# Filler matmuls on the tensor engine at three waiting points (end of the first neighbour sum, start of the third, inside the GRU gates)

A Trainium2 kernel in raw Bass, reviewed for correctness before it was run.

## The reference

~~~python
import numpy as np
import jax
import jax.numpy as jnp
def _softmax(x, axis=-1):
    return jax.nn.softmax(x, axis=axis)
def _gelu(x):
    return jax.nn.gelu(x, approximate=True)
def _silu(x):
    return jax.nn.silu(x)
def _sigmoid(x):
    return jax.nn.sigmoid(x)
def _layernorm(x, axis=-1, eps=1e-05):
    m = jnp.mean(x, axis=axis, keepdims=True)
    v = jnp.var(x, axis=axis, keepdims=True)
    return (x - m) / jnp.sqrt(v + eps)
def _scatter_add(tgt, idx, src, axis=0):
    return tgt.at[idx].add(src)
def _segment_sum(src, seg, n):
    return jax.ops.segment_sum(src, seg, n)
kernel_name = 'mk_gnn_resnorm_d4_gnn_r32_e90716'
def setup_inputs(seed: int=0):
    np.random.seed(seed)
    _w = jnp.asarray
    def _rec_inputs():
        import jax
        import jax.numpy as jnp
        _gk = jax.random.key(seed)
        x = -0.000202 + 1 * jax.random.normal(jax.random.fold_in(_gk, 1), (3125, 128), jnp.float32)
        _s = jax.random.randint(jax.random.fold_in(_gk, 2), (50000,), 0, 3125, jnp.int32)
        _d = jax.random.randint(jax.random.fold_in(_gk, 3), (50000,), 0, 3125, jnp.int32)
        _loop = jnp.arange(3125, dtype=jnp.int32)
        src = jnp.concatenate([_s, _d, _loop])
        dst = jnp.concatenate([_d, _s, _loop])
        _o = jnp.argsort(dst, stable=True)
        src = src[_o]
        dst = dst[_o]
        edge_attr_64 = 0.000189758 + 1.00013 * jax.random.normal(jax.random.fold_in(_gk, 13), (103125, 64), jnp.float32)
        return (x, src, dst, edge_attr_64)
    x, src, dst, edge_attr_64 = _rec_inputs()
    def _L0_gnn_setup():
        import jax, jax.numpy as jnp
        import numpy as np
        N, D, H, E = (50000, 128, 128, 25000)
        def _gcn_layer(x, W, b, row, col, norm, n):
            h = x @ W
            msg = h[row] * norm[:, None]
            out = jax.ops.segment_sum(msg, col, num_segments=n)
            return out + b
        key = jax.random.key(seed)
        k1, k2, k3, k4 = jax.random.split(key, 4)
        x = jax.random.normal(k1, (N, D), dtype=jnp.float32)
        edge_index = jax.random.randint(k2, (2, E), 0, N, dtype=jnp.int64)
        g1 = (6.0 / (D + H)) ** 0.5
        g2 = (6.0 / (H + H)) ** 0.5
        W1 = jax.random.uniform(k3, (D, H), jnp.float32, -g1, g1)
        W2 = jax.random.uniform(k4, (H, H), jnp.float32, -g2, g2)
        b1 = jnp.zeros((H,), jnp.float32)
        b2 = jnp.zeros((H,), jnp.float32)
        return {'x': x, 'W1': W1, 'b1': b1, 'W2': W2, 'b2': b2, 'edge_index': edge_index}
    _L0_gnn_all = _L0_gnn_setup()
    _L0_gnn_in = {k: v for k, v in _L0_gnn_all.items() if k in ('W1', 'b1', 'W2', 'b2')}
    del _L0_gnn_all
    def _L1_gnn_setup():
        import jax, jax.numpy as jnp
        import numpy as np
        NUM_STEPS = 1
        def _seg_mean(vals, idx, num_nodes):
            s = jax.ops.segment_sum(vals, idx, num_segments=num_nodes)
            cnt = jax.ops.segment_sum(jnp.ones((vals.shape[0],), vals.dtype), idx, num_segments=num_nodes)
            return s / jnp.maximum(cnt, 1.0)[:, None]
        def _gru_cell(a, h, w_ih, w_hh, b_ih, b_hh):
            gi = a @ w_ih.T + b_ih
            gh = h @ w_hh.T + b_hh
            H = h.shape[1]
            i_r, i_z, i_n = (gi[:, :H], gi[:, H:2 * H], gi[:, 2 * H:])
            h_r, h_z, h_n = (gh[:, :H], gh[:, H:2 * H], gh[:, 2 * H:])
            r = jax.nn.sigmoid(i_r + h_r)
            z = jax.nn.sigmoid(i_z + h_z)
            n = jnp.tanh(i_n + r * h_n)
            return (1.0 - z) * n + z * h
        key = jax.random.key(seed)
        ks = jax.random.split(key, 8)
        N, E, H = (3125, 20000, 128)
        sc = 1.0 / np.sqrt(H)
        feat = jax.random.normal(ks[0], (N, H), jnp.float32)
        src = jax.random.randint(ks[1], (E,), 0, N, jnp.int32)
        dst = jax.random.randint(ks[2], (E,), 0, N, jnp.int32)
        W_in = jax.random.normal(ks[3], (H, H), jnp.float32) * sc
        W_out = jax.random.normal(ks[4], (H, H), jnp.float32) * sc
        w_ih = jax.random.normal(ks[5], (3 * H, 2 * H), jnp.float32) * sc
        w_hh = jax.random.normal(ks[6], (3 * H, H), jnp.float32) * sc
        return {'feat': feat, 'src': src, 'dst': dst, 'W_in': W_in, 'b_in': jnp.zeros((H,), jnp.float32), 'W_out': W_out, 'b_out': jnp.zeros((H,), jnp.float32), 'w_ih': w_ih, 'w_hh': w_hh, 'b_ih': jnp.zeros((3 * H,), jnp.float32), 'b_hh': jnp.zeros((3 * H,), jnp.float32)}
    _L1_gnn_all = _L1_gnn_setup()
    _L1_gnn_in = {k: v for k, v in _L1_gnn_all.items() if k in ('W_in', 'b_in', 'W_out', 'b_out', 'w_ih', 'w_hh', 'b_ih', 'b_hh')}
    del _L1_gnn_all
    def _L2_gnn_setup():
        import jax, jax.numpy as jnp
        import numpy as np
        N_NODES = 50000
        N_EDGES = 25000
        N_GRAPHS = 64
        NEG_SLOPE = 0.01
        def leaky_relu(x):
            return jnp.where(x >= 0, x, NEG_SLOPE * x)
        key = jax.random.key(seed)
        ks = jax.random.split(key, 10)
        x = jax.random.normal(ks[0], (N_NODES, 128), dtype=jnp.float32)
        edge_index = jax.random.randint(ks[1], (2, N_EDGES), 0, N_NODES, dtype=jnp.int64)
        edge_attr = jax.random.normal(ks[2], (N_EDGES, 64), dtype=jnp.float32)
        u = jax.random.normal(ks[3], (N_GRAPHS, 64), dtype=jnp.float32)
        batch = jnp.sort(jax.random.randint(ks[4], (N_NODES,), 0, N_GRAPHS, dtype=jnp.int64))
        s1 = 1.0 / np.sqrt(256)
        w1 = jax.random.uniform(ks[5], (256, 256), jnp.float32, -s1, s1)
        b1 = jnp.zeros((256,), jnp.float32)
        w2 = jax.random.uniform(ks[6], (256, 256), jnp.float32, -s1, s1)
        b2 = jnp.zeros((256,), jnp.float32)
        w3 = jax.random.uniform(ks[7], (256, 128), jnp.float32, -s1, s1)
        b3 = jnp.zeros((128,), jnp.float32)
        return {'x': x, 'edge_index': edge_index, 'edge_attr': edge_attr, 'u': u, 'batch': batch, 'w1': w1, 'b1': b1, 'w2': w2, 'b2': b2, 'w3': w3, 'b3': b3}
    _L2_gnn_all = _L2_gnn_setup()
    _L2_gnn_in = {k: v for k, v in _L2_gnn_all.items() if k in ('u', 'w1', 'b1', 'w2', 'b2', 'w3', 'b3')}
    del _L2_gnn_all
    def _L3_gnn_setup():
        import jax, jax.numpy as jnp
        import numpy as np
        N, E = (50000, 25000)
        D_IN, D_H, D_OUT = (128, 256, 128)
        key = jax.random.key(seed)
        ks = jax.random.split(key, 10)
        x = jax.random.normal(ks[0], (N, D_IN), dtype=jnp.float32)
        src = jax.random.randint(ks[1], (E,), 0, N, dtype=jnp.int32)
        dst = jax.random.randint(ks[2], (E,), 0, N, dtype=jnp.int32)
        def w(k, fi, fo):
            return jax.random.normal(k, (fi, fo), dtype=jnp.float32) / np.sqrt(fi).astype(np.float32)
        return {'x': x, 'src': src, 'dst': dst, 'Ws0': w(ks[3], D_IN, D_H), 'Wn0': w(ks[4], D_IN, D_H), 'b0': jnp.zeros((D_H,), jnp.float32), 'Ws1': w(ks[5], D_H, D_OUT), 'Wn1': w(ks[6], D_H, D_OUT), 'b1': jnp.zeros((D_OUT,), jnp.float32)}
    _L3_gnn_all = _L3_gnn_setup()
    _L3_gnn_in = {k: v for k, v in _L3_gnn_all.items() if k in ('Ws0', 'Wn0', 'b0', 'Ws1', 'Wn1', 'b1')}
    del _L3_gnn_all
    return {'x': x, 'src': src, 'dst': dst, 'edge_attr_64': edge_attr_64, 'L0_gnn_W1': _L0_gnn_in['W1'], 'L0_gnn_b1': _L0_gnn_in['b1'], 'L0_gnn_W2': _L0_gnn_in['W2'], 'L0_gnn_b2': _L0_gnn_in['b2'], 'L1_gnn_W_in': _L1_gnn_in['W_in'], 'L1_gnn_b_in': _L1_gnn_in['b_in'], 'L1_gnn_W_out': _L1_gnn_in['W_out'], 'L1_gnn_b_out': _L1_gnn_in['b_out'], 'L1_gnn_w_ih': _L1_gnn_in['w_ih'], 'L1_gnn_w_hh': _L1_gnn_in['w_hh'], 'L1_gnn_b_ih': _L1_gnn_in['b_ih'], 'L1_gnn_b_hh': _L1_gnn_in['b_hh'], 'L2_gnn_u': _L2_gnn_in['u'], 'L2_gnn_w1': _L2_gnn_in['w1'], 'L2_gnn_b1': _L2_gnn_in['b1'], 'L2_gnn_w2': _L2_gnn_in['w2'], 'L2_gnn_b2': _L2_gnn_in['b2'], 'L2_gnn_w3': _L2_gnn_in['w3'], 'L2_gnn_b3': _L2_gnn_in['b3'], 'L3_gnn_Ws0': _L3_gnn_in['Ws0'], 'L3_gnn_Wn0': _L3_gnn_in['Wn0'], 'L3_gnn_b0': _L3_gnn_in['b0'], 'L3_gnn_Ws1': _L3_gnn_in['Ws1'], 'L3_gnn_Wn1': _L3_gnn_in['Wn1'], 'L3_gnn_b1': _L3_gnn_in['b1']}
def reference(x, src, dst, edge_attr_64, L0_gnn_W1, L0_gnn_b1, L0_gnn_W2, L0_gnn_b2, L1_gnn_W_in, L1_gnn_b_in, L1_gnn_W_out, L1_gnn_b_out, L1_gnn_w_ih, L1_gnn_w_hh, L1_gnn_b_ih, L1_gnn_b_hh, L2_gnn_u, L2_gnn_w1, L2_gnn_b1, L2_gnn_w2, L2_gnn_b2, L2_gnn_w3, L2_gnn_b3, L3_gnn_Ws0, L3_gnn_Wn0, L3_gnn_b0, L3_gnn_Ws1, L3_gnn_Wn1, L3_gnn_b1):
    import jax
    import jax.numpy as jnp
    def _L0_gnn_ref(x, W1, b1, W2, b2, edge_index):
        import jax, jax.numpy as jnp
        import numpy as np
        N, D, H, E = (50000, 128, 128, 25000)
        def _gcn_layer(x, W, b, row, col, norm, n):
            h = x @ W
            msg = h[row] * norm[:, None]
            out = jax.ops.segment_sum(msg, col, num_segments=n)
            return out + b
        n = x.shape[0]
        loop = jnp.arange(n, dtype=edge_index.dtype)
        row = jnp.concatenate([edge_index[0], loop])
        col = jnp.concatenate([edge_index[1], loop])
        deg = jax.ops.segment_sum(jnp.ones_like(col, dtype=x.dtype), col, num_segments=n)
        dis = jnp.where(deg > 0, jax.lax.rsqrt(jnp.maximum(deg, 1.0)), 0.0)
        norm = dis[row] * dis[col]
        h = jax.nn.relu(_gcn_layer(x, W1, b1, row, col, norm, n))
        return _gcn_layer(h, W2, b2, row, col, norm, n)
    def _L1_gnn_ref(feat, src, dst, W_in, b_in, W_out, b_out, w_ih, w_hh, b_ih, b_hh):
        import jax, jax.numpy as jnp
        import numpy as np
        NUM_STEPS = 1
        def _seg_mean(vals, idx, num_nodes):
            s = jax.ops.segment_sum(vals, idx, num_segments=num_nodes)
            cnt = jax.ops.segment_sum(jnp.ones((vals.shape[0],), vals.dtype), idx, num_segments=num_nodes)
            return s / jnp.maximum(cnt, 1.0)[:, None]
        def _gru_cell(a, h, w_ih, w_hh, b_ih, b_hh):
            gi = a @ w_ih.T + b_ih
            gh = h @ w_hh.T + b_hh
            H = h.shape[1]
            i_r, i_z, i_n = (gi[:, :H], gi[:, H:2 * H], gi[:, 2 * H:])
            h_r, h_z, h_n = (gh[:, :H], gh[:, H:2 * H], gh[:, 2 * H:])
            r = jax.nn.sigmoid(i_r + h_r)
            z = jax.nn.sigmoid(i_z + h_z)
            n = jnp.tanh(i_n + r * h_n)
            return (1.0 - z) * n + z * h
        N = feat.shape[0]
        h = feat
        for _ in range(NUM_STEPS):
            feat_in = h @ W_in.T + b_in
            feat_out = h @ W_out.T + b_out
            a_in = _seg_mean(feat_in[src], dst, N)
            a_out = _seg_mean(feat_out[dst], src, N)
            a = jnp.concatenate((a_in, a_out), axis=1)
            h = _gru_cell(a, h, w_ih, w_hh, b_ih, b_hh)
        return h
    def _L2_gnn_ref(x, edge_index, edge_attr, u, batch, w1, b1, w2, b2, w3, b3):
        import jax, jax.numpy as jnp
        import numpy as np
        N_NODES = 50000
        N_EDGES = 25000
        N_GRAPHS = 64
        NEG_SLOPE = 0.01
        def leaky_relu(x):
            return jnp.where(x >= 0, x, NEG_SLOPE * x)
        col = edge_index[1]
        agg = jax.ops.segment_sum(edge_attr, col, num_segments=x.shape[0])
        h = jnp.concatenate([x, agg, u[batch]], axis=1)
        h = leaky_relu(h @ w1 + b1)
        h = leaky_relu(h @ w2 + b2)
        return h @ w3 + b3
    def _L3_gnn_ref(x, src, dst, Ws0, Wn0, b0, Ws1, Wn1, b1):
        import jax, jax.numpy as jnp
        import numpy as np
        N, E = (50000, 25000)
        D_IN, D_H, D_OUT = (128, 256, 128)
        n = x.shape[0]
        deg = jax.ops.segment_sum(jnp.ones_like(dst, dtype=x.dtype), dst, num_segments=n)
        inv_deg = (1.0 / jnp.maximum(deg, 1.0))[:, None]
        def sage_conv(h, Ws, Wn, b):
            agg = jax.ops.segment_sum(h[src], dst, num_segments=n) * inv_deg
            return h @ Ws + agg @ Wn + b
        h = jax.nn.relu(sage_conv(x, Ws0, Wn0, b0))
        out = sage_conv(h, Ws1, Wn1, b1)
        return out
    edge_index = jnp.stack([src, dst])
    batch0 = jnp.zeros((3125,), jnp.int32)
    x = _layernorm(x + _L0_gnn_ref(x, L0_gnn_W1, L0_gnn_b1, L0_gnn_W2, L0_gnn_b2, edge_index), axis=-1)
    x = _layernorm(x + _L1_gnn_ref(x, src, dst, L1_gnn_W_in, L1_gnn_b_in, L1_gnn_W_out, L1_gnn_b_out, L1_gnn_w_ih, L1_gnn_w_hh, L1_gnn_b_ih, L1_gnn_b_hh), axis=-1)
    x = _layernorm(x + _L2_gnn_ref(x, edge_index, edge_attr_64, L2_gnn_u, batch0, L2_gnn_w1, L2_gnn_b1, L2_gnn_w2, L2_gnn_b2, L2_gnn_w3, L2_gnn_b3), axis=-1)
    x = _layernorm(x + _L3_gnn_ref(x, src, dst, L3_gnn_Ws0, L3_gnn_Wn0, L3_gnn_b0, L3_gnn_Ws1, L3_gnn_Wn1, L3_gnn_b1), axis=-1)
    return x
_drawn_inputs = setup_inputs
def setup_inputs(seed=0):
    import zlib
    import numpy as np
    out = dict(_drawn_inputs(seed))
    spreads = {'L0_gnn_b1': (0.0, 0.1),
     'L0_gnn_b2': (0.0, 0.1),
     'L1_gnn_b_in': (0.0, 0.313),
     'L1_gnn_b_out': (0.0, 0.1),
     'L1_gnn_b_ih': (0.0, 0.1),
     'L1_gnn_b_hh': (0.0, 0.415),
     'L2_gnn_b1': (0.0, 0.535),
     'L2_gnn_b2': (0.0, 0.1),
     'L2_gnn_b3': (0.0, 0.1),
     'L3_gnn_b0': (0.0, 0.1),
     'L3_gnn_b1': (0.0, 0.1)}
    factors = {}
    for name, (base, spread) in spreads.items():
        noise = np.random.default_rng([zlib.crc32(name.encode()), seed]).standard_normal(out[name].shape)
        drawn = base * np.exp(spread * noise) if base else spread * noise
        out[name] = jnp.asarray(drawn.astype(out[name].dtype))
    for name, factor in factors.items():
        out[name] = (out[name] * factor).astype(out[name].dtype)
    return out
~~~

## The kernel before

This version passed the check below.

Parts that the change does not touch are left out, as marked.

~~~python
from contextlib import ExitStack
import concourse.bass as bass
from concourse import mybir
F32 = mybir.dt.float32
F32R = mybir.dt.float32r
BF16 = mybir.dt.bfloat16
FP16 = mybir.dt.float16
U8 = mybir.dt.uint8
I32 = mybir.dt.int32
ALU = mybir.AluOpType
ACT = mybir.ActivationFunctionType
AX = mybir.AxisListType
N = 3125
E = 103125
D = 128
DE = 64
LO, HI = 125, 25
BW = 5
NBK = N // BW
BK = BW * HI
GB = 20
NGP = -(-NBK // GB)
UNITS = [(g, i, n) for g in range(NGP) for i, n in ((0, 4), (4, 4), (8, 4), (12, 4), (16, 4)) if g * GB + i + n <= NBK] + [(NGP - 1, 4, 1)]
NU = len(UNITS)
UB = 5
QL = 126
NQ = 5
Q_AT = (0, QL, 2 * QL, 3 * QL, NBK + 1 - QL)
SLOTS = 256
PARTS_KEY = ((0, 0), (0, 1), (0, 2), (0, 3), (0, 4), (1, 2), (1, 3), (1, 4))
NK = len(PARTS_KEY)
EW = 25
NE = N // EW
TE = 8
ECAP = TE * 128
EB = 4
RE = 2 * EB
RD = 3 * EB
EPP = E // LO
GE = 33
NG = E // GE
GP = EPP // GE
CH = 392
NC = 8
NP = CH * NC
SETS = ((0, 6), (6, 4), (10, 6), (16, 3), (19, 6))
SET_D, SET_A = 6, 4
PAIRS = HI // 2
PAIRED = 2 * PAIRS * LO
SENT = PAIRS - 1
NS = NBK + 1
INDEX_BANKS = ((0, QL), (QL, NS))
EPS = 1e-5
FOLDED_AT = 4 * (DE + 1)
X_FROM = 36
X_EVERY = 2
X_STEPS = 17
assert LO * HI == N and HI % 2 == 1 and PAIRED + LO == N and EPP * LO == E and GP * GE == EPP and NBK * BW == N and Q_AT[3] + QL >= Q_AT[4] and Q_AT[4] % 2 == 0 and QL % 2 == 0 and NE * EW == N and NGP * EB - 3 == NE
def gnn_program(nc, x, src, dst, edge_attr, p, out):
    with ExitStack() as ctx:
        def sb(name, shape, dt):
            return ctx.enter_context(nc.sbuf_tensor(name, shape, dt))
        def sem(name):
            return ctx.enter_context(nc.semaphore(name))
        counts_all = sb("counts", [D, HI, NP], U8)
        counts = counts_all[:LO, :, :]
        xT = sb("xT", [D, NP], F32)
        eaT = sb("eaT", [D, NP], F32)
        rowb = sb("rowb", [D, NP], F32)
        wa = sb("wa", [D, HI * D], F32)
        wb = sb("wb", [D, HI * D], F32)
        with ExitStack() as first_part:
            early = first_part.enter_context(nc.sbuf_tensor("early", [D, 2 * HI * D + 2 * NP], F32))
        f_hi_all = sb("f_hi", [D, HI, D], F32R)
        f_lo_all = sb("f_lo", [D, HI, D], F32R)
        with ExitStack() as second_part:
            gate_more = second_part.enter_context(nc.sbuf_tensor("gate_more", [D, 4, CH], F32))
        stage_all = sb("stage", [D, 2 * NP], F32R)
        f_hi, f_lo, stage = f_hi_all[:LO, :, :], f_lo_all[:LO, :, :], stage_all[:LO, :]
        ident = sb("ident", [128, 128], F32)
        ident_bf = sb("ident_bf", [128, 128], BF16)
        ident_h = sb("ident_h", [128, 128], FP16)
        mean_w = sb("mean_w", [D, 1], F32)
        cols = sb("cols", [D, 32], F32)
        wl1 = sb("wl1", [D, 12 * D], F32)
        wl3 = sb("wl3", [D, 8 * D], F32)
        n_small = wl1[:LO, 192:336]
        tmp = sb("tmp", [D, 4, CH], F32)
        dis_col = sb("dis_col", [LO, HI], F32)
        in_inv = sb("in_inv", [LO, HI], F32)
        small = sb("small", [D, 16], F32)
        ones_bf = small[:, 11:12].bitcast(BF16)[:, 0:1]
        g_rows_r = sb("g_rows_r", [LO, 2 * D], F32R)[:, :]
        dis_tmp = tmp[:LO, 3, 0:HI]
        dis_rest = tmp[:LO, 3, 32:32 + HI]
        dis_part = tmp[:LO, 3, 64:64 + 3 * HI].bitcast(BF16)[:, 0:3 * HI].rearrange("p (k h) -> p k h", k=3)
        tmp_row = tmp[:LO, :, :].rearrange("p a b -> p (a b)")
        unlike_junk = tmp_row[:, 0:500].bitcast(U8)
        unlike = tmp_row[:, 600:640]
        corner = tmp_row[:, 640:640 + LO]
        bank = [ctx.enter_context(nc.psum_tensor(f"bank{i}", [128, 512], F32)) for i in range(8)]
        feat_d = nc.dram_tensor("feat_d", [N, 2 * D], F32).ap()
        deg_d = nc.dram_tensor("deg_d", [NP], F32).ap()
        gate_w_d = nc.dram_tensor("gate_w_d", [D, 6 * D], F32).ap()
        free = counts[:, :, :].rearrange("p a b -> p (a b)")
        before = free[:, 0:GP * NS * 2].bitcast(BF16).rearrange("p (g b) -> p g b", g=GP)
        at_free = GP * NS * 2 + 700
        block_no = free[:, at_free:at_free + NS * 2].bitcast(FP16)
        last_dst = free[:, at_free + 2000:at_free + 2000 + GP * 4].bitcast(F32)
        unsorted = free[:, at_free + 4000:at_free + 4000 + EPP * 4].bitcast(F32)
        dst_i = free[:, at_free + 8000:at_free + 8000 + EPP * 4].bitcast(I32)
        dst_next = free[:, at_free + 12000:at_free + 12000 + EPP * 4].bitcast(I32)
        free_all = counts_all[:, :, :].rearrange("p a b -> p (a b)")
        picked = free_all[:QL, at_free + 20000:at_free + 20000 + NQ * QL * 4].bitcast(F32)
        first_edge = free_all[:QL, at_free + 23000:at_free + 23000 + NQ * 4].bitcast(F32)
        lists_i = wa[:QL, 0:NQ * 2 * SLOTS].bitcast(I32)
        list_at = 1800
        half_i = eaT[:QL, list_at - 2 * SLOTS:list_at - SLOTS].bitcast(I32)
        src_odd = eaT[:QL, list_at - SLOTS:list_at]
        hi_i = eaT[:QL, list_at:list_at + SLOTS].bitcast(I32)
        dst_25 = eaT[:QL, list_at + SLOTS:list_at + 2 * SLOTS]
        list_bf = eaT[:QL, list_at + 2 * SLOTS:list_at + 4 * SLOTS].bitcast(BF16).rearrange("p (q k s) -> p q k s", q=2, k=2)
        edge_at = list_at + 4 * SLOTS
        starts_f = eaT[0:1, edge_at:edge_at + NE + 1]
        ends_f = eaT[0:1, edge_at + 128:edge_at + 128 + NE + 1]
        spans = ends_f
        early_bf = early[:, :].bitcast(BF16)
        tmp_f = tmp[:, :, :].rearrange("p a b -> p (a b)")
        nl, nk = GB * 128 * 2, GB * NK * HI
        oh_lo = [early_bf[:, r * nl:(r + 1) * nl].rearrange("p (b l j) -> p b l j", l=128, j=2) for r in range(2)]
        oh_key = [early_bf[:, 2 * nl + r * nk:2 * nl + (r + 1) * nk].rearrange("p (b m k j) -> p b m k j", m=NK, k=HI, j=2) for r in range(2)]
        key_list = early_bf[:, 2 * nl + 2 * nk:2 * nl + 2 * nk + (NBK + 1) * NK].rearrange("p (b m j) -> p b m j", m=NK, j=2)
        last_at = NGP * GB - GB
        key_last = wl3[:, 810:816].bitcast(BF16).rearrange("p (b m j) -> p b m j", m=2, j=2)
        nh = EB * TE * EW
        nd = nh + 8
        oh_dst_row = [rowb[:, r * nd:(r + 1) * nd] for r in range(2)]
        oh_dst = [a[:, 0:nh].rearrange("p (j w) -> p j w", w=EW) for a in oh_dst_row]
        fold = wl3[:, 256:288]
        apart = wl3[:, 288:288 + 2 * EB * (DE + 1)].rearrange("p (r k f) -> p r k f", r=2, k=EB)
        lo_list = tmp_f[:, 0:NBK + 1].bitcast(BF16).rearrange("p (b j) -> p b j", j=2)
        at = [NBK + 1]
        def carve(n):
            at[0] += n
            return tmp_f[:, at[0] - n:at[0]]
        iota_l = carve(128).bitcast(BF16).rearrange("p (l j) -> p l j", j=2)
        iota_w = wl1[:, 400:400 + EB * TE * EW].rearrange("p (j w) -> p j w", w=EW)
        dst_e = carve(RD * TE).bitcast(I32).rearrange("p (r j) -> p r j", r=RD)
        starts_i = carve(NE + 1)[0:1, :].bitcast(I32)
        key_base = carve(NQ)
        past_block = carve(NQ)
        past_two = carve(NQ)
        oh_last = carve(3 * 2 * HI).bitcast(BF16).rearrange("p (b m k j) -> p b m k j", m=2, k=HI, j=2)
        crowded = carve(NQ)
        list_idx = carve(NQ).bitcast(I32)
        one_bf = wb[:, 6 * TE * DE:6 * TE * DE + 1].bitcast(BF16)[:, 0:1]
        upper = [a[:, :].bitcast(BF16).rearrange("p (w h) -> p w h", h=2) for a in oh_dst_row]
        ea_in = [a[:, r * TE * DE:(r + 1) * TE * DE].rearrange("p (j f) -> p j f", j=TE)
                 for a, n in ((wb, 6), (rowb[:, 2 * nd:], RE - 6)) for r in range(n)]
        w_order = [f"wih{i}" for i in range(6)] + [f"whh{i}" for i in range(3)]
        wt = {n: wl1[:, (i + 3) * D:(i + 4) * D] for i, n in enumerate(w_order)}
        gate_w = wl1[:, 3 * D:9 * D]
# ... lines 163 to 174 left out
        BIAS_AT, PARTS = 96, 3
# ... lines 176 to 184 left out
        C_BR, C_BZ, C_EPS = 19, 20, 21
        C_BN, C_BF, FOLD_AT = 28, 29, 400
        C_BIN, C_BOUT, C_MIN, C_MOUT, C_MID, C_LOW = 22, 23, 24, 25, 26, 27
# ... lines 188 to 252 left out
        ALIKE = [(h, g, min(8, PAIRS - g), r) for h in range(PAIRS) for g in range(h, PAIRS, 8) for r in range(2)]
        ALIKE += [(h, None, min(8, PAIRS - h), 0) for h in range(0, PAIRS, 8)]
        ALIKE.sort(key=lambda a: -a[2])
        ALIKE = [a for j in range(NC) for a in (ALIKE[j], ALIKE[-1 - j])] + ALIKE[NC:-NC]
        LOOKS = {(0, c): (2 * c, 2 * c + 1) for c in range(NC)}
# ... lines 258 to 264 left out
        GROUPS = [(g, min(4, HI - g)) for g in range(0, HI, 4)]
        NGR = len(GROUPS)
        NORM_BANK = ((2, 3, 4, 5, 6, 7, 2), (4, 5, 6, 4, 5, 6, 5), (5, 6, 7, 5, 6, 7, 2), (4, 5, 6, 7, 4, 5, 6))
        BACK_BANK = ((4, 5, 6, 7, 4, 5, 6), (7, 7, 7, 7, 7, 7, 7), (4, 5, 6, 7, 4, 5, 6))
        PARTS_OF = ((0, 3, 5, NGR), (0, 3, 5, NGR), (0, 3, 5, NGR), (0, 3, 5, NGR))
        ACT_SCALES = ((0, 1, 2, 3, 4, 5), (0, 1, 2), (3, 4), (0, 1, 2, 3, 4, 6))
# ... lines 271 to 323 left out
        R_TILES = NC + 1 + 5
        R_SUMS = R_TILES + 8 + NC
        R_NODES = R_SUMS + 2 * NC + NGR
# ... lines 327 to 336 left out
        GENERAL = (("attr", dst), (src, dst), (src, dst), (src, dst), ("ones", src), (dst, src), (src, dst), (src, dst))
        ODD = (4, 5)
# ... lines 339 to 509 left out
        def _(pool):
            nc.gpsimd.iota(block_no, pattern=[[1, NS]], base=0, channel_multiplier=0,
                           allow_small_or_imprecise_dtypes=True).then_inc(s["const_made"], 1)
            nc.gpsimd.memset(ident[:, :], 0.0).then_inc(s["pool_w"], 1)
            nc.gpsimd.memset(ident_bf[:, :], 0.0).then_inc(s["pool_w"], 1)
            nc.gpsimd.memset(ident_h[:, :], 0.0).then_inc(s["pool_w"], 1)
            pool.wait_ge(s["pool_w"], 3)
            for m in (ident, ident_bf, ident_h):
                nc.gpsimd.affine_select(out=m[:, :], in_=m[:, :], compare_op=ALU.not_equal, fill=1.0, base=0,
                                        pattern=[[-1, 128]], channel_multiplier=1).then_inc(s["const_made"], 1)
# ... lines 520 to 857 left out
        def _(dve):
# ... lines 859 to 867 left out
            def list_starts(q):
                b, at_q = (0, 0) if q == 0 else (1, Q_AT[q] - QL)
                nc.vector.scalar_tensor_tensor(picked[:, q * QL:(q + 1) * QL], bank[b][:QL, at_q:at_q + QL], float(GE), ident[:QL, :QL],
                                               ALU.mult, ALU.mult, accum_out=first_edge[:, q:q + 1]).then_inc(s["dve_w"], 1)
                dve.wait_ge(s["dve_w"], landed.next())
# ... lines 873 to 916 left out
            dve.wait_ge(s["slots_clean"], 1)
            nc.vector.tensor_reduce(fold, ident[:, :].rearrange("p (c w) -> p w c", c=4), AX.X, ALU.add)
            make_lists(0)
            dve.wait_ge(s["before_summed"], 2)
# ... lines 921 to 1034 left out
            for m, a in ((C_MIN, BIAS_AT), (C_MOUT, BIAS_AT + PARTS)):
                nc.vector.tensor_reduce(cols[:, m:m + 1], ident[:, a:a + PARTS], AX.X, ALU.add)
            nc.vector.tensor_reduce(cols[:, C_MID:C_MID + 1], ident[:, BIAS_AT:BIAS_AT + 2 * PARTS].rearrange("p (k n) -> p k n", k=2)[:, :, 1:3], AX.XY, ALU.add)
            nc.vector.tensor_reduce(cols[:, C_LOW:C_LOW + 1], ident[:, BIAS_AT + 2:BIAS_AT + 2 * PARTS:PARTS], AX.X, ALU.add).then_inc(s["masks_made"], 1)
            dve.wait_ge(s["bias_kept"], 1)
            dve.wait_ge(s["masks_made"], 1)
# ... lines 1041 to 1444 left out
        def _(pe):
# ... lines 1446 to 1470 left out
            def x_turned(i):
# ... lines 1472 to 1477 left out
                for h in range(n):
                    last = nc.tensor.transpose(bank[7][:, h * LO:(h + 1) * LO], xn[:, g + h, :], ident[:LO, :LO])
                last.then_inc(s["xt_made"], 1)
            def x_times_w(i):
# ... lines 1482 to 1490 left out
                r = g % 2
                pe.wait_ge(s["lo_hot"], g + 1)
                pe.wait_ge(s["key_hot"], g + 1)
                for u, (ug, i, n) in enumerate(UNITS):
                    if ug != g:
                        continue
                    if u >= UB:
                        pe.wait_ge(s["unit_kept"], u - UB + 1)
                    for b in range(n):
                        keys = oh_key[r][:, (i + b) // 2, :, :, (i + b) % 2].rearrange("p m k -> p (m k)")
                        mm(bank[u % UB][:, b * BK:(b + 1) * BK], oh_lo[r][:, i + b, :, 0], keys[:, 0:BK], start=True, stop=False)
                        if g == NGP - 1:
                            mm(bank[u % UB][:, b * BK:b * BK + 2 * HI], oh_lo[r][:, i + b, :, 1],
                               oh_last[:, (i + b) // 2, :, :, (i + b) % 2].rearrange("p m k -> p (m k)"), start=False, stop=False)
                        last = mm(bank[u % UB][:, b * BK + 2 * HI:(b + 1) * BK], oh_lo[r][:, i + b, :, 1], keys[:, BK:NK * HI], start=False, stop=True)
                    last.then_inc(s["unit_made"], 1)
                if 1 <= g + 1 < NQ:
                    transpose_lists(g + 1)
                pe.wait_ge(s["dst_hot"], g + 1)
                if g >= 2:
                    pe.wait_ge(s["ea_kept"], g - 1)
                pe.wait_ge(ea_ready[r], 16 * edges_of_side(g))
                for k, e in enumerate(edge_blocks(g)):
                    for j in range(TE):
                        quad = 32 * (j % 4)
                        at = (k * TE + j) * EW
                        mm(bank[5 + r][quad:quad + 32, k * (DE + 1):k * (DE + 1) + DE], oh_dst_row[r][:, at:at + 32], ea_in[e % RE][:, j, :], start=(j < 4), stop=(j >= 4))
                    for j in range(TE):
                        quad = 32 * (j % 4)
                        at = (k * TE + j) * EW
                        last = mm(bank[5 + r][quad:quad + 32, k * (DE + 1) + DE:(k + 1) * (DE + 1)], upper[r][:, at:at + 32, 1], one_bf, start=(j < 4), stop=(j >= 4))
                    last.then_inc(s["ea_made"], 1)
                if g:
                    fold_quads(g - 1)
                if 0 <= g - X_STEPS < 2 * NGR:
                    (x_turned, x_times_w)[(g - X_STEPS) % 2]((g - X_STEPS) // 2)
            fold_quads(NGP - 1)
            pe.wait_ge(s["ea_kept"], NGP)
            for h in range(2 * SENT, HI):
                last = mm(bank[7][:LO, h:h + 1], eaT[DE:DE + 1, tile_nodes(h)], ident[DE:DE + 1, DE:DE + 1], start=True, stop=True)
            last.then_inc(s["deg_turned"], 1)
            pe.wait_ge(s["unit_kept"], NU)
            pe.nop().then_inc(s["g_used"], 1)
            pe.nop().then_inc(s["o_used"], 1)
            pe.wait_ge(s["flag_part"], 2)
            mm(bank[3][0:1, 0:1], g_any[:QL, :], mean_w[:QL, 0:1], start=True, stop=True).then_inc(s["flag_made"], 1)
            taken = flag_of(pe)
            general_products(pe, 0, taken, [("xt_kept", NGR)])
            pe.wait_ge(s["raw_in"], 64)
            for g in range(3):
                n = 4 if g < 2 else 1
                for i in range(n):
                    last = nc.tensor.transpose(bank[g][:, i * D:(i + 1) * D], raw[:, 2 + 4 * g + i, :], ident[:, :])
                last.then_inc(s["raw_t"], 1)
            pe.wait_ge(s["raw_kept"], 3)
            pe.wait_ge(s["bias_w_made"], 1)
            for g in range(3):
                for k in range(2):
                    mm(bank[1][:, FOLD_AT + g:FOLD_AT + g + 1], wt[f"wih{2 * g + k}"], cols[:, C_BIN + k:C_BIN + k + 1], start=(k == 0), stop=(k == 1))
            for i in range(6):
                last = mm(bank[i // 4][:, i % 4 * D:(i % 4 + 1) * D], raw[:, i % 2, :], wt[f"wih{i}"], start=True, stop=True)
                if i in (3, 5):
                    last.then_inc(s["fold_made"], 1)
            for g in range(3):
                for k in range(2):
                    last = mm(bank[2][:, g * D:(g + 1) * D], bias_w[:, k, :], wt[f"wih{2 * g + k}"], start=(k == 0), stop=(k == 1))
            last.then_inc(s["fold_made"], 1)
            def sum_chunk(q, t, h, between=None, looking=False, middle=None):
                for u, (first, n) in enumerate(SETS):
                    if u % 2 == 0:
                        m = h * 3 + u // 2
                        pe.wait_ge(s["set_d_ready"], t * 6 + (24 * q + m + 1))
                    else:
                        m = h * 2 + u // 2
                        pe.wait_ge(s["set_a_ready"], t * 4 + (16 * q + m + 1))
                    if h == 0:
                        pe.wait_ge(s["f_lo_made"], q * NGR + (first + n - 1) // 4 + 1)
                    if u == 0:
                        wait_bank(q, t, h)
                    if u == 2 and looking:
                        if (q, t * 2 + h) == (2, 1):
                            wait_scaled(pe, 0, 6)
                            wait_scaled(pe, 0, 1)
                        for j in looks(q, t * 2 + h):
                            turned(j)
                    if u == 2 and middle is not None:
                        middle(t * 2 + h)
                    if u == 3 and between is not None:
                        between(t * 2 + h)
                    rhs = set_buffer(u, m)
                    for k in range(n):
                        mm(bank[h][:, 0:CH], f_hi[:, first + k, :], rhs[:, k, :], start=(first + k == 0), stop=False)
                        last = mm(bank[h][:, 0:CH], f_lo[:, first + k, :], rhs[:, k, :], start=False, stop=(first + k == HI - 1))
                    last.then_inc(s["set_a_used"] if u % 2 else s["set_d_used"], 1)
            def turned(j):
                h, g, n, r = ALIKE[j]
                if j >= 2:
                    pe.wait_ge(s["unlike_made"], j - 1)
                if look_bank(j) is bank[7] and look_bank(j - 1) is bank[7]:
                    pe.wait_ge(s["unlike_made"], j)
                for i in range(n):
                    of = words[:, HI - 1, (h + i) * LO:(h + i + 1) * LO] if g is None else words[:, 2 * (g + i) + r, h * LO:(h + 1) * LO]
                    last = nc.tensor.transpose(look_bank(j)[:, :].bitcast(FP16)[:LO, i * 126:i * 126 + LO], of, ident_h[:LO, :LO])
                last.then_inc(s["unlike_t"], 1)
            def neighbour_sum(q):
                with pe.Fori(0, NC // 2) as t:
                    for h in range(2):
                        sum_chunk(q, t, h)
            def wait_bank(q, t, h):
                v = NC * q + h - 1
                if v >= 0:
                    pe.wait_ge(s["sum_kept"], t * 2 + v)
                elif t:
                    pe.wait_ge(s["sum_kept"], t * 2 + v)
            def node_tiles(i, emit, name):
                for k, (g, n) in enumerate(GROUPS):
                    pe.wait_ge(s[name], chunks_for[k])
                    if k >= 4:
                        pe.wait_ge(s["f_lo_made"], i * NGR + k - 3)
                    for h in range(n):
                        last = emit(bank[4 + k % 4][:LO, h * D:(h + 1) * D], tile_nodes(g + h))
                    last.then_inc(s["nodes_made"], 1)
            def spread(bnk, parts, n):
                for h in range(n):
                    for k in range(3):
                        last = mm(bnk[:, h * LO:(h + 1) * LO], parts[:, k, h:h + 1].to_broadcast([LO, D]), ident_bf[:LO, :LO], start=(k == 0), stop=(k == 2))
                return last
            def row(i, parts):
                for k, (g, n) in enumerate(GROUPS):
                    if k >= 4:
                        pe.wait_ge(s["row_kept"], NGR * i + k - 3)
                    spread(bank[4 + k % 4], parts[:, :, g:g + n], n).then_inc(s["row_made"], 1)
            def node_group(i, k, name, value):
                g, n = GROUPS[k]
                pe.wait_ge(s[name], value)
                earlier = [b for b in range(k) if NORM_BANK[i][b] == NORM_BANK[i][k]]
                if earlier:
                    wait_scaled(pe, i, earlier[-1])
                for h in range(n):
                    last = nc.tensor.transpose(bank[NORM_BANK[i][k]][:LO, h * D:(h + 1) * D], norm_columns(i, k, h), ident[:, :])
                last.then_inc(s["norm_t"], 1)
            def back_group(i, k):
                g, n = GROUPS[k]
                wait_scaled(pe, i, k)
                if i == 1 and k == 0:
                    pe.wait_ge(s["bu_made"], 1)
                earlier = [b for b in range(k) if BACK_BANK[i][b] == BACK_BANK[i][k]]
                if earlier:
                    wait_back(pe, i, earlier[-1])
                for h in range(n):
                    last = nc.tensor.transpose(bank[BACK_BANK[i][k]][:, h * LO:(h + 1) * LO], z_group(i, k)[:, h, :], ident[:LO, :LO])
                last.then_inc(s["norm_back"], 1)
            pe.wait_ge(s["w_in"], 14 * 16)
            pe.wait_ge(s["raw_kept"], 3)
            pe.wait_ge(s["dis_split"], 4)
            row(0, dis_part)
            def state_tiles(k):
                g, n = GROUPS[k]
                for h in range(n):
                    last = mm(bank[4 + k % 4][:LO, h * D:(h + 1) * D], wa[:, tile_nodes(g + h)], wt["L0_gnn_W2"], start=True, stop=True)
                return last
            def corner_turned(c):
                for k in range(4):
                    if chunks_for[k] + 1 == c:
                        if k == 0:
                            pe.wait_ge(s["corner_made"], 3)
                        pe.wait_ge(s["fm_more"], chunks_for[k])
                        state_tiles(k).then_inc(s["nodes_made"], 1)
                if c == 0:
                    pe.wait_ge(s["row_kept"], NGR)
                    pe.wait_ge(s["corner_made"], 1)
                    nc.tensor.transpose(bank[4][:LO, 0:LO], corner, ident[:LO, :LO]).then_inc(s["corner_made"], 1)
            for c in range(NC):
                sum_chunk(0, c // 2, c % 2, corner_turned, looking=True)
            def tiles_again():
                pe.wait_ge(s["fm_again_f"], NC - 1)
                for k in range(4):
                    last = state_tiles(k)
                last.then_inc(s["fm_again_t"], 1)
            general_products(pe, 1, taken, [("sum_kept", NC), ("fm_more", NC - 1)], tiles_again)
            def last_tiles(c):
                if c == 0:
                    pe.wait_ge(s["fm_more"], NC)
                    for k in range(4, NGR):
                        state_tiles(k).then_inc(s["nodes_made"], 1)
            def transposed_values(c):
                for k in range(5):
                    if chunks_for[k] == c:
                        node_group(0, k, "y_made", chunks_for[k])
            for c in range(NC):
                sum_chunk(1, c // 2, c % 2, transposed_values, looking=True, middle=last_tiles)
            general_products(pe, 2, taken, [("sum_kept", 2 * NC), ("norm_scale", 2), ("norm_za", scaled_count(0, 3))])
            with pe.If(taken):
                pe.wait_ge(s["g_redo"], NC + 1)
                for k, (g, n) in enumerate(GROUPS[0:5]):
                    for h in range(n):
                        last = nc.tensor.transpose(bank[NORM_BANK[0][k]][:LO, h * D:(h + 1) * D], norm_columns(0, k, h), ident[:, :])
                    last.then_inc(s["g_redo"], 1)
                pe.wait_ge(s["g_redo"], R_TILES + 8)
            for k in (5, 6):
                node_group(0, k, "y_made", NC)
            def back_in_sum(c):
                if c:
                    if c - 1 < 4:
                        wait_scaled(pe, 0, c + 1)
                    back_group(0, c - 1)
            for c in range(NC):
                if c == NC - 1:
                    pe.wait_ge(s["odd_made"], 1)
                    mm(bank[2][0:1, 0:1], g_odd[:LO, :], mean_w[:LO, 0:1], start=True, stop=True).then_inc(s["flag_odd"], 1)
                sum_chunk(2, c // 2, c % 2, back_in_sum, looking=True)
            general_products(pe, 3, taken, [("sum_kept", 3 * NC), ("xt_a", 4), ("xt_d", 3)])
            odd_kind = flag_of_odd(pe)
            def input_gates(c, g, two_sums):
                last = mm(bank[g][:, 0:CH], wt[f"wih{2 * g}"], wa[:, chunk(c)], start=True, stop=not two_sums and g == 2)
                if two_sums:
                    mm(bank[g][:, 0:CH], wt[f"wih{2 * g + 1}"], wb[:, chunk(c)], start=False, stop=False)
                if g < 2:
                    last = mm(bank[g][:, 0:CH], wt[f"whh{g}"], xT[:, chunk(c)], start=False, stop=not two_sums)
                if two_sums:
                    last = mm(bank[g][:, 0:CH], bias_bf[:, g * D:(g + 1) * D], has_edges[:, chunk(c)], start=False, stop=True)
                last.then_inc(s["gates_done"], 1)
            def gates(two_sums):
                for c in range(NC):
                    if c:
                        pe.wait_ge(s["gate_r"], c)
                    input_gates(c, 0, two_sums)
                    if c:
                        pe.wait_ge(s["gate_z"], c)
                    else:
                        pe.wait_ge(s["sum_kept"], 3 * NC)
                    input_gates(c, 1, two_sums)
                    if c:
                        pe.wait_ge(s["gate_h"], c)
                    mm(bank[3][:, 0:CH], wt["whh2"], xT[:, chunk(c)], start=True, stop=True).then_inc(s["gates_done"], 1)
                    if c:
                        pe.wait_ge(s["gate_t"], c)
                    input_gates(c, 2, two_sums)
                    if c in (2, 3, 4, 6, 7):
                        k = (2, 3, 4, 6, 7).index(c)
                        node_group(1, k, "gate_y", chunks_for[k])
                    if c == 4:
                        pe.wait_ge(s["l2w_in"], 80)
                        for m in range(2):
                            last = mm(bank[7][:, m:m + 1], l2w1u[:, m * D:(m + 1) * D], cols[0:DE, C_U:C_U + 1], start=True, stop=True)
                        last.then_inc(s["l2_bias"], 1)
                    if c in (6, 7):
                        back_group(1, c - 6)
            def inputs_there():
                pe.wait_ge(s["ws_made"], 1)
                pe.wait_ge(s["sum_kept"], 3 * NC - 1)
                wait_back_all(pe, 0)
            with pe.If(odd_kind):
                inputs_there()
                pe.wait_ge(s["sum_kept"], 3 * NC)
                for k in ODD:
                    general_products(pe, k, None, [])
                pe.wait_ge(s["ws_again"], 16)
                gates(True)
                pe.wait_ge(s["ea_twice"], 32)
            with pe.Else():
                inputs_there()
                gates(False)
            def hidden1(c):
                if c >= 1:
                    pe.wait_ge(s["l2_b1"], c)
                wait_back(pe, 1, ((c + 1) * CH - 1) // (4 * LO))
                for m in range(2):
                    mm(bank[m][:, 0:CH], l2w1x[:, m * D:(m + 1) * D], xT[:, chunk(c)], start=True, stop=False)
                if c == 0:
                    pe.wait_ge(s["ea_twice"], 16)
                mm(bank[0][:, 0:CH], l2w1a[:, 0:D], eaT[0:DE, chunk(c)], start=False, stop=True)
                mm(bank[1][:, 0:CH], l2w1b, eaT[DE:2 * DE, chunk(c)], start=False, stop=True).then_inc(s["l2_h1"], 1)
            def hidden2(c):
                pe.wait_ge(s["l2_a1"], c + 1)
                if c >= 1:
                    pe.wait_ge(s["l2_b2"], c)
                else:
                    pe.wait_ge(s["l2w_in"], 96)
                for m in range(2):
                    for k in range(2):
                        last = mm(bank[2 + m][:, 0:CH], l2w2[:, k, m * D:(m + 1) * D], l2_hidden(0, c, k), start=(k == 0), stop=(k == 1))
                last.then_inc(s["l2_h2"], 1)
            def result(c):
                pe.wait_ge(s["l2_a2"], c + 1)
                if c >= 1:
                    pe.wait_ge(s["y_made"], NC + c)
                for k in range(2):
                    last = mm(bank[4][:, 0:CH], l2w3[:, k, :], l2_hidden(1, c, k), start=(k == 0), stop=(k == 1))
                last.then_inc(s["l2_y"], 1)
            pe.wait_ge(s["gate_r"], NC)
            pe.wait_ge(s["gate_z"], NC)
            hidden1(0)
            back_group(1, 2)
            node_group(1, 5, "gate_y", NC)
            for c in range(NC + 1):
                if c + 1 < NC:
                    hidden1(c + 1)
                if c == NC - 1:
                    hidden2(c)
                if c >= 1:
                    if c == 1:
                        wait_scaled(pe, 1, 3)
                    result(c - 1)
                if c < NC - 1:
                    hidden2(c)
                if c < 4:
                    back_group(1, c + 3)
                if c == 0:
                    node_group(1, 6, "gate_y", NC)
                if c in (2, 3, 4):
                    if c == 2:
                        wait_scaled(pe, 1, 6)
                    if c == 4:
                        wait_back(pe, 1, 6)
                    node_group(2, c - 2, "y_made", NC + chunks_for[c - 2])
                if c == 7:
                    node_group(2, 3, "y_made", NC + chunks_for[3])
            for k in (4, 5, 6):
                node_group(2, k, "y_made", NC + chunks_for[k])
            neighbour_sum(3)
            general_products(pe, 6, taken, [("sum_kept", 4 * NC)])
            for k in range(NGR):
                back_group(2, k)
            pe.wait_ge(s["l3w_in"], 64)
            for c in range(NC):
                pe.wait_ge(s["sum_kept"], 4 * NC)
                wait_back_all(pe, 2, min(((c + 1) * CH - 1) // (4 * LO), NGR - 1))
                if c >= 2:
                    pe.wait_ge(s["l3_hk"], c - 1)
                for m in range(2):
                    mm(bank[2 * (c % 2) + m][:, 0:CH], ws0[:, m * D:(m + 1) * D], xT[:, chunk(c)], start=True, stop=False)
                    last = mm(bank[2 * (c % 2) + m][:, 0:CH], wn0[:, m * D:(m + 1) * D], wa[:, chunk(c)], start=False, stop=True)
                last.then_inc(s["l3_h"], 1)
            def hidden_tile(o, n):
                mm(o, wb[:, n], wn1[:, 0, :], start=True, stop=False)
                return mm(o, eaT[:, n], wn1[:, 1, :], start=False, stop=True)
            node_tiles(4, hidden_tile, "l3_hk")
            def own_state(b, c):
                mm(bank[b][:, 0:CH], ws1[:, 0, :], wb[:, chunk(c)], start=True, stop=False)
                return mm(bank[b][:, 0:CH], ws1[:, 1, :], eaT[:, chunk(c)], start=False, stop=True)
            def between(c):
                if c + 1 < NC:
                    if c >= 1:
                        pe.wait_ge(s["pre_made"], c)
# ... lines 1836 to 1845 left out
            with pe.If(taken):
# ... lines 1847 to 1849 left out
                for k, (g, n) in enumerate(GROUPS):
                    for h in range(n):
                        last = nc.tensor.transpose(bank[k][:LO, h * D:(h + 1) * D], norm_columns(3, k, h), ident[:, :])
                    last.then_inc(s["g_redo"], 1)
_INS = ["x", "src", "dst", "edge_attr_64",
# ... lines 1855 to 1858 left out
def kernel(**inputs):
# ... lines 1860 to 1865 left out
    for name in _INS:
        a = _np.ascontiguousarray(inputs[name])
        arrays[f"in_{name}"] = a
        args[name] = nc.dram_tensor(f"in_{name}", a.shape, _mybir.dt.from_np(a.dtype), kind="ExternalInput").ap()
    out = nc.dram_tensor("out", (N, D), F32, kind="ExternalOutput").ap()
# ... lines 1871 to 1874 left out
~~~

## The change

The change keeps the PE array busy across three known gaps so that its clock does not fall back to the slow rate before the next dense stretch. A helper, `keep_running(n)`, issues `n` identity-by-identity fp32 matmuls into columns 400 to 511 of bank 0. The sums and gates there use only the first `CH` = 392 columns, so the filler overwrites no result. The counts 12, 9 and 13 are sized to the three gaps, and no semaphore is added or moved.

~~~diff
--- before.py
+++ after.py
@@ -54,8 +54,9 @@
 FOLDED_AT = 4 * (DE + 1)
 X_FROM = 36
 X_EVERY = 2
 X_STEPS = 17
+IDLE_AT = 400
 assert LO * HI == N and HI % 2 == 1 and PAIRED + LO == N and EPP * LO == E and GP * GE == EPP and NBK * BW == N and Q_AT[3] + QL >= Q_AT[4] and Q_AT[4] % 2 == 0 and QL % 2 == 0 and NE * EW == N and NGP * EB - 3 == NE
 def gnn_program(nc, x, src, dst, edge_attr, p, out):
     with ExitStack() as ctx:
         def sb(name, shape, dt):
@@ -1591,8 +1592,11 @@
                 for i in range(n):
                     of = words[:, HI - 1, (h + i) * LO:(h + i + 1) * LO] if g is None else words[:, 2 * (g + i) + r, h * LO:(h + 1) * LO]
                     last = nc.tensor.transpose(look_bank(j)[:, :].bitcast(FP16)[:LO, i * 126:i * 126 + LO], of, ident_h[:LO, :LO])
                 last.then_inc(s["unlike_t"], 1)
+            def keep_running(n):
+                for _ in range(n):
+                    mm(bank[0][:, IDLE_AT:512], ident[:, :], ident[:, 0:512 - IDLE_AT], start=True, stop=True)
             def neighbour_sum(q):
                 with pe.Fori(0, NC // 2) as t:
                     for h in range(2):
                         sum_chunk(q, t, h)
@@ -1661,8 +1665,9 @@
                     pe.wait_ge(s["corner_made"], 1)
                     nc.tensor.transpose(bank[4][:LO, 0:LO], corner, ident[:LO, :LO]).then_inc(s["corner_made"], 1)
             for c in range(NC):
                 sum_chunk(0, c // 2, c % 2, corner_turned, looking=True)
+            keep_running(12)
             def tiles_again():
                 pe.wait_ge(s["fm_again_f"], NC - 1)
                 for k in range(4):
                     last = state_tiles(k)
@@ -1688,8 +1693,9 @@
                     last.then_inc(s["g_redo"], 1)
                 pe.wait_ge(s["g_redo"], R_TILES + 8)
             for k in (5, 6):
                 node_group(0, k, "y_made", NC)
+            keep_running(9)
             def back_in_sum(c):
                 if c:
                     if c - 1 < 4:
                         wait_scaled(pe, 0, c + 1)
@@ -1727,8 +1733,10 @@
                         pe.wait_ge(s["gate_t"], c)
                     input_gates(c, 2, two_sums)
                     if c in (2, 3, 4, 6, 7):
                         k = (2, 3, 4, 6, 7).index(c)
+                        if c == 6:
+                            keep_running(13)
                         node_group(1, k, "gate_y", chunks_for[k])
                     if c == 4:
                         pe.wait_ge(s["l2w_in"], 80)
                         for m in range(2):
~~~

## The check

The check is the build for the chip, then a run in the instruction-level simulator with its race detector on. The run must end, and the outputs must be finite and agree with the reference within bounds. The ways it can end:

A. it passes
B. a data race: two accesses to the same memory (SBUF, PSUM or DRAM) that nothing orders, a PSUM bank conflict among them
C. a semaphore race: a wait that different increments can meet, or an increment or clear that is not ordered with a wait and can change what the wait sees
D. deadlock or hang: instructions wait on each other for ever, whether the build finds the cycle, the simulator stops, or the run times out
E. NaN or inf turns up in an output or on the way
F. wrong values: finite, but they differ from the reference by more than the check allows
G. a read of memory that was never written or still holds another tile's data, or an access out of bounds
H. the build refuses the kernel: no space, an operand or instruction that the hardware rules do not allow, or a check of the builder such as low-precision accumulation
I. the chip stops the program with an error

## The review, before the run

**Shapes, dtypes and build.** `bank[0][:, IDLE_AT:512]` has 112 columns and `ident[:, 0:512 - IDLE_AT]` has 112. The stationary operand is the full 128×128 fp32 `ident`. The output lies inside one bank, and fp32 `ident` is already a matmul operand elsewhere. Safe.

**Operand lifetime.** GpSimd writes `ident` at the start. PE transposes and the DVE `fold` and mask reductions read it long before these points. No write to it appears after its setup. Safe.

**Values.** The sums and gates in bank 0 use `0:CH`, which is 0 to 391, so the filler columns do not overlap them. The `FOLD_AT` = 400 columns are in bank 1, not bank 0.

**Written-bits.** `start=True` clears the bits of the whole 2 KiB bank. This would hurt only an open group. Chunk 6 of the first sum closed with `stop=(first + k == HI - 1)`. `input_gates(6, 0)` closed in both variants, by `whh0` or by the `bias_bf` matmul. The next user of bank 0 begins with `start=True`. Reading columns whose bits a later start cleared already happens in the unit loop, where several `b` groups share a bank. Safe.

**Semaphores and deadlock.** The filler neither waits nor increments, so every count is as before. It only delays PE by a finite amount.

**Order of bank 0, site 2 (`keep_running(9)`).** The two `node_group(0, k, "y_made", NC)` calls wait for all eight y chunks. Those depend on the second sum's reads of banks 0 and 1. Very likely ordered.

**Order of bank 0, site 1 (`keep_running(12)`).** Chunks alternate banks, so chunk 6 is in bank 0 and chunk 7 in bank 1.
- For chunk 7, `wait_bank(0, 3, 1)` has v = 0 and waits for `sum_kept` ≥ 6, so only chunks 0 to 5 are known to be evacuated.
- `corner_turned(7)` waits for `fm_more` ≥ 6, because `chunks_for[3]` is 6. That again says nothing of chunk 6.
- `turned(14)` and `turned(15)` wait for `unlike_made` ≥ 13 and 14, which are looks issued in the middle of chunk 6.
- The wait that frees bank 0 is `wait_bank(1, 0, 0)`: v = 7, so `sum_kept` ≥ 7. It comes after the filler.

By the visible code, PE may therefore write bank 0 while another engine still reads chunk 6 out of it. In time, chunk 7's 50 matmuls probably hide this, but no visible semaphore does.

**Order of bank 0, site 3 (`keep_running(13)` at c = 6).** This place deserves the least trust. PE has passed `gate_r`, `gate_z`, `gate_h` and `gate_t`, each ≥ 6, and all of them belong to chunk 5. `input_gates(6, 0)` has just filled `bank[0][:, 0:CH]` for chunk 6, and its reader increments `gate_r` to 7. PE waits for 7 only at c = 7. The following `node_group(1, 3, "gate_y", 6)` wait is also for chunk 5 and comes after the filler. So 13 full-partition writes to bank 0 are unordered with the read of the r gate, in both the `odd_kind` and the `Else` copy.

**Do disjoint columns help?** The Trainium skill's page "PSUM — Partial Sum Buffer" says that two engines on one bank and quadrant collide even at disjoint columns. It advises guarding by bank, not by address. The filler covers all four quadrants, so columns 400 to 511 separate the data but not the bank. A checker that compares exact bytes would accept this. One that treats a bank as the unit reports PE against the evacuating engine.

**Remaining doubt.** The evacuating engines' programs are not shown, so a hidden order at site 1 is possible. At site 3 every wait before the filler is visible and none covers chunk 6.

Chances: A 0.35, B 0.58, C 0.01, D 0.01, E 0.01, F 0.01, G 0.01, H 0.01, I 0.01.

Forecast: B

## The result

The version failed with a data race.

~~~text
PsumBankConflict: PSUM bank conflict (core 0): Activation READ(bank0) and the earlier PE WRITE(bank0) both use PSUM bank 0, partitions 0-31, and nothing orders them: the earlier instruction is PE instruction #5135 and engine Activation is only synchronized with PE instructions through #5124. Two engines may not access one 2048-byte PSUM bank within the same 32-partition quadrant at the same time, reads included and whether or not their bytes overlap (here partitions 0-127 on PE and 0-127 on Activation): the bank is one single-ported RAM per partition and the hardware does not arbitrate. On trn2 the NEFF runs to completion and NRT reports TRAINIUM_NC_ERROR_TYPE_PSUM_COLLISION (NRT_EXEC_COMPLETED_WITH_ERR, code 1004), a colliding read can return corrupted data and a colliding Activation or DVE write is mostly dropped; measured for every pairing of a PE write, an Activation read or write and a DVE read or write in one block, clean across quadrants and across banks. Order the two with a semaphore wait, or put them on different banks. (neuron-cc's scheduler fences such pairs, in a pass concourse does not run; Tile serializes the accesses to each PSUM bank.)
Prior Instruction I-11944 :  PE Matmult out=[dt.float32@bank0_set+400:[[512, 128], [1, 112]]] in=[dt.float32@ident_set:[[128, 128], [1, 112]], dt.float32@ident_set:[[128, 128], [1, 128]]] start_tensor_calc=True stop_tensor_calc=True tile_size=(128, 128) tile_position=(0, 0) 
Current Instruction I-3054 : ACT Activation wait:S[gate_y]>=5 out=[dt.float32@tmp_set:[[1568, 128], [1, 392]]] in=[dt.float32@bank0_set:[[512, 128], [1, 392]], dt.float32@cols_set+19:[[32, 128], [1, 1]], 1, 0] func=ActivationFunctionType.Sigmoid  update:S[gate_r]++1
~~~

## The repair

A later version passed the same check. Against the failing version:

~~~diff
--- before.py
+++ after.py
@@ -1587,21 +1587,21 @@
                 h, g, n, r = ALIKE[j]
                 if j >= 2:
                     pe.wait_ge(s["unlike_made"], j - 1)
                 if look_bank(j) is bank[7] and look_bank(j - 1) is bank[7]:
                     pe.wait_ge(s["unlike_made"], j)
                 for i in range(n):
                     of = words[:, HI - 1, (h + i) * LO:(h + i + 1) * LO] if g is None else words[:, 2 * (g + i) + r, h * LO:(h + 1) * LO]
                     last = nc.tensor.transpose(look_bank(j)[:, :].bitcast(FP16)[:LO, i * 126:i * 126 + LO], of, ident_h[:LO, :LO])
                 last.then_inc(s["unlike_t"], 1)
-            def keep_running(n):
+            def keep_running(b, n):
                 for _ in range(n):
-                    mm(bank[0][:, IDLE_AT:512], ident[:, :], ident[:, 0:512 - IDLE_AT], start=True, stop=True)
+                    mm(bank[b][:, IDLE_AT:512], ident[:, :], ident[:, 0:512 - IDLE_AT], start=True, stop=True)
             def neighbour_sum(q):
                 with pe.Fori(0, NC // 2) as t:
                     for h in range(2):
                         sum_chunk(q, t, h)
             def wait_bank(q, t, h):
                 v = NC * q + h - 1
                 if v >= 0:
                     pe.wait_ge(s["sum_kept"], t * 2 + v)
                 elif t:
@@ -1660,19 +1660,20 @@
                             pe.wait_ge(s["corner_made"], 3)
                         pe.wait_ge(s["fm_more"], chunks_for[k])
                         state_tiles(k).then_inc(s["nodes_made"], 1)
                 if c == 0:
                     pe.wait_ge(s["row_kept"], NGR)
                     pe.wait_ge(s["corner_made"], 1)
                     nc.tensor.transpose(bank[4][:LO, 0:LO], corner, ident[:LO, :LO]).then_inc(s["corner_made"], 1)
             for c in range(NC):
                 sum_chunk(0, c // 2, c % 2, corner_turned, looking=True)
-            keep_running(12)
+            pe.wait_ge(s["sum_kept"], NC - 1)
+            keep_running(0, 12)
             def tiles_again():
                 pe.wait_ge(s["fm_again_f"], NC - 1)
                 for k in range(4):
                     last = state_tiles(k)
                 last.then_inc(s["fm_again_t"], 1)
             general_products(pe, 1, taken, [("sum_kept", NC), ("fm_more", NC - 1)], tiles_again)
             def last_tiles(c):
                 if c == 0:
                     pe.wait_ge(s["fm_more"], NC)
@@ -1688,19 +1689,19 @@
             with pe.If(taken):
                 pe.wait_ge(s["g_redo"], NC + 1)
                 for k, (g, n) in enumerate(GROUPS[0:5]):
                     for h in range(n):
                         last = nc.tensor.transpose(bank[NORM_BANK[0][k]][:LO, h * D:(h + 1) * D], norm_columns(0, k, h), ident[:, :])
                     last.then_inc(s["g_redo"], 1)
                 pe.wait_ge(s["g_redo"], R_TILES + 8)
             for k in (5, 6):
                 node_group(0, k, "y_made", NC)
-            keep_running(9)
+            keep_running(0, 9)
             def back_in_sum(c):
                 if c:
                     if c - 1 < 4:
                         wait_scaled(pe, 0, c + 1)
                     back_group(0, c - 1)
             for c in range(NC):
                 if c == NC - 1:
                     pe.wait_ge(s["odd_made"], 1)
                     mm(bank[2][0:1, 0:1], g_odd[:LO, :], mean_w[:LO, 0:1], start=True, stop=True).then_inc(s["flag_odd"], 1)
@@ -1729,19 +1730,20 @@
                     if c:
                         pe.wait_ge(s["gate_h"], c)
                     mm(bank[3][:, 0:CH], wt["whh2"], xT[:, chunk(c)], start=True, stop=True).then_inc(s["gates_done"], 1)
                     if c:
                         pe.wait_ge(s["gate_t"], c)
                     input_gates(c, 2, two_sums)
                     if c in (2, 3, 4, 6, 7):
                         k = (2, 3, 4, 6, 7).index(c)
                         if c == 6:
-                            keep_running(13)
+                            pe.wait_ge(s["bu_made"], 1)
+                            keep_running(7, 13)
                         node_group(1, k, "gate_y", chunks_for[k])
                     if c == 4:
                         pe.wait_ge(s["l2w_in"], 80)
                         for m in range(2):
                             last = mm(bank[7][:, m:m + 1], l2w1u[:, m * D:(m + 1) * D], cols[0:DE, C_U:C_U + 1], start=True, stop=True)
                         last.then_inc(s["l2_bias"], 1)
                     if c in (6, 7):
                         back_group(1, c - 6)
             def inputs_there():
~~~

## Why

**The fault.** `keep_running` writes `bank[0][:, IDLE_AT:512]` with `start=True`. At c == 6 of `gates`, it runs after `input_gates(c, 2, two_sums)` and before the `node_group` call. Bank 0 then holds the r gate's sums for chunk 6, put there by `input_gates(c, 0, two_sums)`. Another engine has to read them and may not have done so yet.

**What PE has waited for.** Before the filler, PE has passed `gate_r`, `gate_z`, `gate_h` and `gate_t`, each at `c` = 6. With eight chunks and one wait per chunk, six increments cover chunks 0 to 5. Chunk 6's read would raise `gate_r` to 7, and PE waits for 7 only at c == 7. None of these waits covers that read, and the tool finds no other order.

**How the message comes about.** The filler is recognisable in the prior instruction, `bank0_set+400:[[512, 128], [1, 112]]` from `ident_set`. The current instruction reads `[1, 392]` from `bank0_set` with func Sigmoid. It takes its bias from `cols_set+19`, which is `C_BR`, and ends `update:S[gate_r]++1`, so it reads the r gate.

That it is chunk 6's read follows by elimination:
- The reads of chunks 0 to 5 are covered by `gate_r` ≥ 6.
- A read of chunk 7 needs sums that PE makes after the filler, so Activation would be synchronized past it.

Activation is synchronized through PE instruction #5124, and the filler is #5135. Columns 400 to 511 are disjoint from 0 to 391, but both sides use all 128 partitions of one bank, and the tool judges by bank and 32-partition quadrant, not by bytes.

**The repair, site 3.** `keep_running(7, 13)` moves this filler to bank 7, so it no longer meets the r gate's read. The preceding `pe.wait_ge(s["bu_made"], 1)` guards what bank 7 last held on this path: the two `l2w1u` columns written at c == 4. `back_group(1, 0)` already took that same wait before it overwrote bank 7. It runs later in this same c == 6 trip and keeps its wait, so the repair only takes the same wait earlier as well. For i == 1, `NORM_BANK` holds only banks 4, 5 and 6, and the next readers of bank 7 follow `back_group`'s own transposes. This is a cure: the accesses are on different banks. The new parameter `b` of `keep_running` only carries the bank number.

**The repair, site 1.** `pe.wait_ge(s["sum_kept"], NC - 1)` asks for seven kept chunks, so chunk 6 has left bank 0. `wait_bank(1, 0, 0)` has v = 7 and made the same demand after the filler. The line has no part in the reported conflict. It makes the order explicit at a place where `wait_bank` had only asked for 6.

**Site 2.** `keep_running(0, 9)` is the same write as before and passed in the later version.

**Not settled.**
- No run isolates site 1. The failing run reported the gate conflict and not that one. Waits on `set_d_ready` or `set_a_ready` may already have ordered it through engine programs that are left out.
- Which of the 13 fillers is #5135, and whether the `odd_kind` or the `Else` copy ran, cannot be counted from the printed lines.
- The producer of `bu_made` is left out. Its role is read from `back_group`.
- No run shows whether the filler shortens the kernel.

## On a chip

It can do harm. The Trainium skill's "PSUM — Partial Sum Buffer" page reports that a TensorE write and a ScalarE read overlapping in time on one bank and quadrant raise `PSUM_COLLISION`, disjoint columns included, and that the colliding read mostly returns wrong data, so the r gate of chunk 6 could be corrupted and the run end with status 1004. Whether the two meet in time on a given run depends on timing, which nothing shown fixes.

## The review in hindsight

The review was right in letter and place. The deciding step was at site 3: it listed the four gate waits as belonging to chunk 5 and noted "PE waits for 7 only at c = 7". It then asked whether disjoint columns help and answered by bank, not by address.

One flaw is at site 1. The review says "no visible semaphore does" after checking `wait_bank`, `corner_turned` and `turned`. `sum_chunk` also waits visibly on `set_d_ready` and `set_a_ready` for every set of chunk 7. If the engine that empties bank 0 raises one of those after its read, the order is there by transitivity. Those two waits belonged in the list as open, though the review's remaining doubt did allow for a hidden order there. The failing run's report does not name site 1.

For a pass at site 3 the review gives one ground, a checker that compares exact bytes. The page it cited already counts disjoint columns of one bank as a collision, so less doubt was warranted at site 3.

## What to carry to other kernels

When dummy or filler matmuls are added to a kernel with hand-written semaphores, treat their output as a write to the whole PSUM bank on every quadrant it covers, because unused columns do not separate engines. At the insertion point, find the results last put in that bank and the semaphore values that all their readers raise, and check that PE has already waited for those values, or for a later increment that puts the order there by transitivity, rather than only for the previous trip's. Check also that no accumulation group is open in that bank, and that the next access to it by another engine is ordered after the filler. If the wait comes only later, consider taking it earlier, after checking that what it waits for does not need PE work that would then come after it, or pick another bank and make the same checks there. The repair here takes a wait earlier at site 1, and at site 3 changes the bank and also takes that bank's own wait earlier.
